# A change to a kernel

A Trainium2 kernel in raw Bass. Each change is traced through the code before it is run; then its result is given, and at the end why.

## The inputs

From the reference program:

~~~python
kernel_name = 'mk_seq_preln_d4_jaxref_r8_d32b67'
~~~

The reference program's inputs, by name, type and shape:

~~~text
L0_attn_hidden_states: float32 [2, 1024, 128]
L0_attn_w_attn: float32 [128, 384]
L0_attn_b_attn: float32 [384]
L0_attn_w_proj: float32 [128, 128]
L0_attn_b_proj: float32 [128]
L0_ffn_w_gate: int32 [384, 128]
L0_ffn_w_up: int32 [384, 128]
L0_ffn_w_down: int32 [128, 384]
L1_attn_Wq: float32 [128, 128]
L1_attn_bq: float32 [128]
L1_attn_Wk: float32 [128, 128]
L1_attn_bk: float32 [128]
L1_attn_Wv: float32 [128, 128]
L1_attn_bv: float32 [128]
L1_ffn_base_W: float32 [128, 128]
L1_ffn_base_b: float32 [128]
L1_ffn_shared_A: float32 [16, 128]
L1_ffn_shared_B: float32 [128, 16]
L1_ffn_routed_A: float32 [6, 16, 128]
L1_ffn_routed_B: float32 [6, 128, 16]
L1_ffn_router_W: float32 [6, 128]
L1_ffn_router_b: float32 [6]
L2_attn_Wq: float32 [128, 128]
L2_attn_bq: float32 [128]
L2_attn_Wk: float32 [128, 128]
L2_attn_bk: float32 [128]
L2_attn_Wv: float32 [128, 128]
L2_attn_bv: float32 [128]
L2_attn_Wo: float32 [128, 128]
L2_attn_bo: float32 [128]
L2_ffn_gate_w: float32 [128, 8]
L2_ffn_w1: float32 [8, 128, 256]
L2_ffn_b1: float32 [8, 256]
L2_ffn_w2: float32 [8, 256, 128]
L2_ffn_b2: float32 [8, 128]
L2_ffn_ln_g: float32 [8, 128]
L2_ffn_ln_b: float32 [8, 128]
L3_attn_W_qkv: float32 [128, 3072]
L3_attn_RF: float32 [16, 64, 64]
L3_attn_W_out: float32 [1024, 128]
L3_attn_b_out: float32 [128]
L3_ffn_gate_w: float32 [8, 128]
L3_ffn_w1: float32 [8, 512, 128]
L3_ffn_w2: float32 [8, 128, 512]
L3_ffn_w3: float32 [8, 512, 128]
~~~

## The kernel

This version passes the check below. Parts that the changes do not touch are left out, as marked.

~~~python
import collections
import itertools
from contextlib import ExitStack
import numpy as np
import concourse.bass as bass
from concourse import mybir
F32 = mybir.dt.float32
BF16 = mybir.dt.bfloat16
F32R = mybir.dt.float32r
I32 = mybir.dt.int32
ALU = mybir.AluOpType
ACT = mybir.ActivationFunctionType
AX = mybir.AxisListType
P = 128
B, S, D = 2, 1024, 128
T = B * S
NT = T // P
CH = 512
NC = T // CH
TPC = CH // P
LN_EPS = 1e-5
class Part:
    def __init__(self, ready, tensor=None, vector=None, scalar=None, gpsimd=None, sync=None,
                 before_norm=None, bias=None, early=True):
        self.ready, self.before_norm, self.bias, self.early = ready, before_norm or {}, bias, early
        self.tensor, self.vector, self.scalar, self.gpsimd, self.sync = tensor, vector, scalar, gpsimd, sync
class Norm:
    def __init__(self, nc, m, k, before, biased, counted):
# ... lines 29 to 34 stand in the diff
        return NC * self.k + c + 1
    def biased_value(self, c):
        return NC * self.biased + c + 1
# ... lines 38 to 43 left out
    def loads(self, n):
        area = self.k % 2
        self.m.loads[area] += n
        return self.m.loaded[area], 16 * self.m.loads[area]
    def done(self, c):
        return NC * self.counted + c + 1
    def after(self, dve, c):
        self.statistics(dve, c)
        if c and self.early:
            self.normalise(dve, c - 1)
    def vector(self, dve):
        while self.counted_stats < NC:
            self.statistics(dve, self.counted_stats)
        while self.counted_xn < NC:
            self.normalise(dve, self.counted_xn)
    def statistics(self, dve, c):
        nc, m = self.nc, self.m
        assert c == self.counted_stats
        self.counted_stats += 1
        dve.wait_ge(*self.before.ready[c])
        for t in range(c * TPC, (c + 1) * TPC):
            last = nc.vector.bn_stats(m.stats[:, t, :], m.x[:, t, :])
        last.then_inc(m.ln_var, 1)
        dve.wait_ge(m.ln_var, 2 * self.value(c) - 1)
        for t in range(c * TPC, (c + 1) * TPC):
            last = nc.vector.bn_aggr(m.meanvar[:, t, :], m.stats[:, t, :])
        last.then_inc(m.ln_var, 1)
    def normalise(self, dve, c):
        nc, m = self.nc, self.m
        self.counted_xn += 1
        dve.wait_ge(m.ln_rstd, 2 * self.value(c))
        for t in range(c * TPC, (c + 1) * TPC):
            last = nc.vector.tensor_scalar(m.xn[:, t, :], m.x[:, t, :], m.meanvar[:, t, 0:1],
                                           m.rstd[:, t:t + 1], ALU.subtract, ALU.mult)
        last.then_inc(m.ln_xn, 1)
    def gpsimd(self, pool, bias):
        nc, m = self.nc, self.m
        if self.k == 0:
            pool.wait_ge(m.set_up, 2)
# ... lines 83 to 88 left out
        for c in range(NC):
            if self.split:
                cs = slice(c * CH, (c + 1) * CH)
                high, low = self.split
                pool.wait_ge(m.x_high_set, self.split_value(c))
                nc.gpsimd.tensor_tensor(low[:, cs], m.xnT[:, cs], high[:, cs].bitcast(F32), ALU.subtract).then_inc(m.x_low_set, 1)
            if bias is not None and not self.bias_late:
                self.add_bias(pool, bias, c)
# ... lines 97 to 113 stand in the diff
            if n >= len(self.banks):
                pe.wait_ge(m.ln_xnT, self.value(n - len(self.banks)))
            for j in range(TPC):
                last = nc.tensor.transpose(m.ps[:, self.banks[n % len(self.banks)], j * P:(j + 1) * P], m.xn[:, n * TPC + j, :], m.ident[:, :])
            last.then_inc(m.ln_turned, 1)
            self.turned += 1
# ... lines 120 to 122 left out
    def copy_xnT(self, act, c):
        nc, m = self.nc, self.m
        while self.copied < min(c + 1, NC):
            n = self.copied
            act.wait_ge(m.ln_turned, self.value(n))
            nc.scalar.activation(m.xnT[:, n * CH:(n + 1) * CH], m.ps[:, self.banks[n % len(self.banks)], :], ACT.Copy).then_inc(m.ln_xnT, 1)
            if self.split:
                act.wait_ge(m.ln_xnT, self.value(n))
                nc.scalar.activation(self.split[0][:, n * CH:(n + 1) * CH], m.xnT[:, n * CH:(n + 1) * CH], ACT.Copy).then_inc(m.x_high_set, 1)
            self.copied += 1
def l0_attn(nc, m, A, sem, sb, norm):
    H, HD, PAD, GH = 16, 8, 32, 4
# ... lines 135 to 137 left out
    QC = S // CH
    SLOTS_Q, SLOTS_K = (0, 0, 0, 1, 1, 2), (0, 1, 2, 1, 0, 0)
    RUNS = [[(0, 0, 1, 3), (1, 3, 1, 2), (2, 5, 1, 1)], [(0, 0, 1, 1), (0, 4, 1, 2), (1, 1, 2, 2), (2, 2, 1, 1)]]
# ... lines 141 to 144 left out
    BUFS, RING, LAG = 3, 6, 3
# ... lines 146 to 148 left out
    log_high, log_low = (m.rounded.take(f"l0a_log_{n}", [P, S], F32R) for n in ("high", "low"))
# ... lines 150 to 152 left out
    bqk = sb("l0a_bqk", [P, 2])
    bv = sb("l0a_bv", [P, D])
    weight = sb("l0a_weight", [P, S])
    identb = sb("l0a_identb", [P, P], BF16)
    before = sb("l0a_before", [P, CH + P], BF16)
    parts = sb("l0a_parts", [P, 3, 2, 2 * CH], BF16)
    vones = sb("l0a_vones", [P, NT, H, HD + 1])
    qs = sb("l0a_qs", [P, BUFS, 2, S], BF16)
    ks = sb("l0a_ks", [P, BUFS, 2, S], BF16)
    negmax = sb("l0a_negmax", [P, 2, GH, TB])
    negrest = sb("l0a_negrest", [P, GH, TPC])
    logw = sb("l0a_logw", [P, S])
    masked = sb("l0a_masked", [P, S])
    nrest = sb("l0a_nrest", [P, GH, TB])
# ... lines 167 to 172 stand in the diff
    o = m.xn
# ... lines 174 to 180 stand in the diff
    stack_in = [sem(f"l0a_stack_in{n}") for n in range(BUFS)]
    mrows_in = [sem(f"l0a_mrows_in{n}") for n in range(BUFS)]
    a_mm, max_set, nsplit, nparts_set, n_turned, mrows_set = (sem(f"l0a_{n}") for n in ("a_mm", "max_set", "nsplit", "nparts_set", "n_turned", "mrows_set"))
# ... lines 184 to 188 left out
    GROUPS = [(qc, kt) for qc in range(QC) for kt in range(TB - 1, TPC * qc - 1, -1)]
    NG = len(GROUPS)
    LAST = [max(n for n, g in enumerate(GROUPS) if g[0] == qc) for qc in range(QC)]
# ... lines 192 to 194 left out
    def probs(g):
        i = g % RING
        return m.xnT[:, :].rearrange("p (h n) -> p h n", h=GH) if i == 0 else ring[:, i - 1, :, :]
# ... lines 198 to 262 left out
    BANK, FREED, EXPS = {}, {}, {}
    def rounds():
# ... lines 265 to 274 left out
        for what, u, n in schedule():
# ... lines 276 to 283 left out
            if what == "turn_num":
                freed[what, u, n] = (o_set, u * QC + n + 1)
        for k, job in enumerate(jobs):
# ... lines 287 to 297 stand in the diff
            sp.dma_start(before[:, at:at + P], A["L0_attn_before"][:, half, :]).then_inc(w_in, 16)
        ones = A["L0_attn_tail"][STACKED:LONG, :].unsqueeze(1).broadcast_to([LONG - STACKED, 2, S])
        for buf in range(BUFS):
            for e in range(2):
                sp.dma_start(ks[HALF * e + STACKED:HALF * e + LONG, buf, :, :], ones).then_inc(tails_in, 16)
        for c in range(NC):
            for j in range(2):
# ... lines 305 to 315 stand in the diff
            if u + 2 < UNITS:
                stack(sp, u + 2)
    def maxima(sp, u):
        sp.wait_ge(mrows_set, u + 1)
        for h in range(GH):
            rows = qs[HALF * (h % 2) + STACKED:HALF * (h % 2) + LONG, u % BUFS, h // 2, :]
            sp.dma_start(rows, mrows[3 * h:3 * h + 3, u % 2, :]).then_inc(mrows_in[u % BUFS], 16)
    def stack(sp, u):
        b, g = divmod(u, G)
        sp.wait_ge(parts_out[b], OUT)
        if u >= BUFS:
            sp.wait_ge(s_mm, 2 * HALVES * (u - BUFS + 1))
        for j, to in enumerate((qs, ks)):
            src = scratch[j].rearrange("s (r h) t -> (s r) h t", h=H)
            for e in range(2):
                first = g * GH + e
                sp.dma_start(to[HALF * e:HALF * e + STACKED, u % BUFS, :, :],
                             src[:, first:first + 3:2, b * S:(b + 1) * S]).then_inc(stack_in[u % BUFS], 16)
    STACK, OUT = 16 * 4, 16 * QC * (len(RUNS[0]) + len(RUNS[1]))
# ... lines 335 to 343 left out
        nc.gpsimd.tensor_tensor(e, e, weight[:, at:at + k].unsqueeze(1).broadcast_to([P, 2, k]), ALU.mult).then_inc(weighed, 1)
    def set_ones(pool):
# ... lines 346 to 351 stand in the diff
        nc.gpsimd.tensor_scalar(logw[:, :], logw[:, :], 1 / SCALE, None, ALU.mult).then_inc(log_steps, 1)
        nc.gpsimd.tensor_scalar(masked[:, :], weight[:, :], 0.0, -1e30, ALU.is_le, ALU.mult).then_inc(log_steps, 1)
        pool.wait_ge(log_steps, 4)
# ... lines 355 to 367 stand in the diff
                n = 2 * c + j
                if n >= 4:
                    pe.wait_ge(rest_set, n - 3)
# ... lines 371 to 374 left out
                mm = nc.tensor.matmul(m.ps[:, 4, t % TPC * P:(t % TPC + 1) * P], m.xnT[:, t * P:(t + 1) * P], w[:, 2, :], start=True, stop=True)
            mm.then_inc(v_mm, 1)
# ... lines 377 to 382 stand in the diff
            return BANK[job]
        def scores_by_query(u, n):
            kind, i, pair = PIECES[n]
            k = u * NP + n
            if n == 0:
                pe.wait_ge(stack_in[u % BUFS], STACK * (u // BUFS + 1))
            wd = piece_width(n)
            first = S - wd if kind == "far" else i * P
            for e in range(2):
# ... lines 392 to 394 left out
                nc.tensor.matmul(m.ps[:, (2 * k + e) % MAX_BANKS, 0:wd], qs[rows, u % BUFS, pair, i * P:(i + 1) * P],
                                      ks[rows, u % BUFS, pair, first:first + wd], start=True, stop=True).then_inc(a_mm, 1)
# ... lines 397 to 402 left out
        def scores_by_key(u, at):
# ... lines 404 to 406 left out
            if n == 0 and p == 0:
                pe.wait_ge(mrows_in[u % BUFS], 16 * GH * (u // BUFS + 1))
# ... lines 409 to 429 left out
        def times_v(u, n):
# ... lines 431 to 437 left out
            if kt == TB - 1:
                if u * QC + qc:
                    pe.wait_ge(num_out, u * QC + qc)
# ... lines 441 to 446 left out
        def turn_numerators(u, qc):
# ... lines 448 to 450 left out
            for j in range(TPC):
                mm = nc.tensor.transpose(m.ps[:, bank, j * P:(j + 1) * P], numT[:, k % 2, j * P:(j + 1) * P], m.ident[:, :])
# ... lines 453 to 458 left out
        for c in range(NC):
            pe.wait_ge(o_set, min(UNITS * QC, (c // QC + 1) * G * QC))
            for j in range(TPC):
                mm = nc.tensor.transpose(m.ps[:, c, j * P:(j + 1) * P], o[:, c * TPC + j, :], m.ident[:, :])
# ... lines 463 to 466 left out
                mm = nc.tensor.matmul(m.ps[:, c, j * P:(j + 1) * P], oT[:, j * P:(j + 1) * P], wo[:, :], start=True, stop=True)
            mm.then_inc(y_mm, 1)
# ... lines 469 to 490 stand in the diff
        act.wait_ge(log_steps, 5)
        nc.scalar.activation(log_high, logw[:, :], ACT.Copy).then_inc(log_steps, 1)
        def exp(u, at):
            n, p = at
# ... lines 495 to 500 stand in the diff
                act.wait_ge(s_mm, 2 * h + e + 1)
                nc.scalar.activation(probs(g)[:, 2 * p + e, 0:wd], m.ps[:, BANK[h, e], 0:wd], ACT.Exp, scale=SCALE).then_inc(exps, 1)
        def take_numerators(u, qc):
            k = u * QC + qc
# ... lines 505 to 507 left out
            nc.scalar.activation(numT[:, k % 2, :], m.ps[:, 7, :], ACT.Copy).then_inc(num_out, 1)
        def take_maxima(u, _):
            act.wait_ge(n_turned, u + 1)
            bank = m.ps[:, BANK["turn_max", u, 0], :].bitcast(BF16)
            nc.scalar.activation(mrows[:, u % 2, :], bank[0:GH * 3, :], ACT.Copy).then_inc(mrows_set, 1)
# ... lines 513 to 516 left out
        for c in range(NC):
# ... lines 518 to 520 left out
            nc.scalar.activation(oT, m.ps[:, c, :], ACT.Copy).then_inc(oT_set, 1)
    def vector(dve, after):
        def left_of_high(n):
            c = n // 2
            cs = slice(c % 2 * CH, (c % 2 + 1) * CH)
            dve.wait_ge(high_set, n + 1)
# ... lines 527 to 547 stand in the diff
        def maximum(u, n):
            kind, i, pair = PIECES[n]
            k = u * NP + n
# ... lines 551 to 562 left out
        def split_maxima(u, _):
# ... lines 564 to 570 left out
            nc.vector.tensor_tensor(nrest[:, :, :], mine, part(0), ALU.subtract).then_inc(nsplit, 1)
# ... lines 572 to 574 left out
            nc.vector.tensor_tensor(part(2), nrest[:, :, :], part(1), ALU.subtract).then_inc(nparts_set, 1)
        def divide(u, qc):
# ... lines 577 to 579 left out
            turned = m.ps[:, BANK["turn_num", u, qc], :].rearrange("p (t h e) -> p t h e", h=GH, e=PAD)
            r = rec[:, k % 2, :].rearrange("p (t h) -> p t h", h=GH)
            nc.vector.reciprocal(r, turned[:, :, :, HD]).then_inc(rec_set, 1)
            dve.wait_ge(rec_set, k + 1)
            t0 = b * TB + qc * TPC
            nc.vector.tensor_tensor(o[:, t0:t0 + TPC, g * GH * HD:(g + 1) * GH * HD].rearrange("p t (h e) -> p t h e", e=HD),
                                    turned[:, :, :, 0:HD], r.unsqueeze(3).broadcast_to([P, TPC, GH, HD]), ALU.mult).then_inc(o_set, 1)
# ... lines 587 to 596 left out
    m.spent += [(p_mm, 2 * NC), (high_set, 2 * NC), (rest_set, 2 * NC), (mid_set, 2 * NC), (low_set, 2 * NC), (v_mm, NC), (v_set, NC),
                (a_mm, 2 * NP * UNITS), (max_set, 2 * NP * UNITS), (nparts_set, UNITS), (n_turned, UNITS), (mrows_set, UNITS),
                (s_mm, 2 * HALVES * UNITS), (weighed, POOL_COUNT[-1]), (pv_mm, NG * UNITS), (num_out, QC * UNITS),
                (num_turned, QC * UNITS), (rec_set, QC * UNITS), (o_set, QC * UNITS), (o_turned, NC), (oT_set, NC), (y_mm, NC), (v_ones, 2),
                (cleared, 1), (nsplit, 3 * UNITS), (tails_in, 16 * 2 * BUFS), (log_steps, 7)]
# ... lines 602 to 608 stand in the diff
    SCALE = 1.0 / 127.0
    m.rounded.fresh()
    x_high, x_low = norm.split_xnT()
# ... lines 612 to 616 left out
    w_in, w_all = norm.loads(1)
# ... lines 618 to 623 left out
    def widen(act):
        act.wait_ge(w_in, w_all)
        nc.scalar.activation(w_up[:, :, :], wi[:, 0:2, :], ACT.Copy).then_inc(w_set, 1)
        nc.scalar.activation(w_down[:, :], wi[:, 2, :], ACT.Copy, scale=SCALE * SCALE).then_inc(w_set, 1)
    def tensor(pe):
        def gates(c):
            norm.wait_xnT(pe, c)
            cs = slice(c * CH, (c + 1) * CH)
            for f in range(FT):
# ... lines 633 to 635 left out
                for half in range(2):
                    out, lhsT = m.ps[:, 2 * (s % 2) + half, :], w_up[:, half, f * P:(f + 1) * P]
                    nc.tensor.matmul(out, lhsT, x_high[:, cs], start=True, stop=False)
                    nc.tensor.matmul(out, lhsT, x_low[:, cs], start=False, stop=True).then_inc(up_done, 1)
# ... lines 640 to 659 left out
    def vector(dve, after):
        def add(c):
            dve.wait_ge(down_done, c + 1)
            xs = m.x[:, c * TPC:(c + 1) * TPC, :]
            nc.vector.tensor_tensor(xs, m.ps[:, 4 + c % 2, :].rearrange("p (j d) -> p j d", d=D), xs, ALU.add).then_inc(x_done, 1)
            after(dve, c)
        for c in range(NC):
            for f in range(FT):
                s = c * FT + f
                dve.wait_ge(up_done, 2 * s + 2)
                dve.wait_ge(sg_done, s + 1)
                nc.vector.tensor_tensor(hT[:, c % 2, f, :], m.ps[:, 2 * (s % 2) + 1, :], sg[:, s % 2, :], ALU.mult).then_inc(h_done, 1)
            if c:
                add(c - 1)
        add(NC - 1)
    return Part([(x_done, norm.done(c)) for c in range(NC)], tensor=tensor, vector=vector, scalar=scalar, sync=sync,
                before_norm={"scalar": widen})
def l1_attn(nc, m, A, sem, sb, norm):
    H, HD = 16, 8
# ... lines 679 to 686 left out
    bias = sb("l1a_bias", [P, 5, D])
# ... lines 688 to 693 left out
    w_in, w_all = norm.loads(8)
# ... lines 695 to 699 left out
    def sync(sp):
# ... lines 701 to 705 left out
        sp.dma_start(bias[:, 0, :], A["L1_attn_bkv"][0:1, :].broadcast_to([P, D])).then_inc(w_in, 16)
        sp.dma_start(bias[:, 1, :], A["L1_attn_bkv"][1:2, :].broadcast_to([P, D])).then_inc(w_in, 16)
        sp.dma_start(bias[:, 4, :], A["L1_attn_bkv"][1:2, :].broadcast_to([P, D])).then_inc(w_in, 16)
    def widen(dve):
        dve.wait_ge(w_in, w_all)
# ... lines 711 to 713 left out
    def rotate(pe):
        pe.wait_ge(w_in, w_all)
# ... lines 716 to 720 left out
    def take_rotated(act):
        act.wait_ge(rot_mm, 1)
        nc.scalar.activation(w[:, 2:4, :].rearrange("p a b -> p (a b)"), m.ps[:, 0, 0:2 * P], ACT.Copy)
        nc.scalar.activation(bias[:, 2:4, :].rearrange("p a b -> p (a b)"), m.ps[:, 0, 2 * P:4 * P], ACT.Copy).then_inc(rot_set, 1)
# ... lines 725 to 739 left out
    def vector(dve, after):
        count = [0]
        def then(ins):
            ins.then_inc(step, 1)
            count[0] += 1
            dve.wait_ge(step, count[0])
        for n, t in enumerate(ORDER):
            dve.wait_ge(mm_done, n + 1)
            dst, k, b0 = (kv0[:, t, :, :], 2, 0) if t < HB else (qkv1[:, t - HB, :, :], 3, 2)
            nc.vector.tensor_tensor(dst, m.ps[:, n % 4, 0:k * D].rearrange("p (a d) -> p a d", d=D), bias[:, b0:b0 + k, :],
                                    ALU.add).then_inc(taken, 1)
        for half in range(2):
            dve.wait_ge(taken, 8 * half + 8)
            hs = slice(half * TPC, (half + 1) * TPC)
            q1, k1, v1 = (qkv1[:, hs, j, :] for j in range(3))
            k0, v0 = (kv0[:, hs, j, :] for j in range(2))
            tile = lambda a: a.rearrange("p (t d) -> p t d", d=D)
            heads = lambda a: a.rearrange("p (g e) -> p g e", e=HD)
            nc.vector.tensor_tensor(tile(prod[:, 0, :]), q1, k0, ALU.mult)
            then(nc.vector.tensor_tensor(tile(prod[:, 1, :]), q1, k1, ALU.mult))
            then(nc.vector.tensor_reduce(sc[:, :, :].rearrange("p a b -> p (a b)"),
                                         prod[:, :, :].rearrange("p a (g e) -> p (a g) e", e=HD), AX.X, ALU.add))
            then(nc.vector.tensor_tensor(mx[:, :], sc[:, 0, :], sc[:, 1, :], ALU.max))
            then(nc.vector.tensor_tensor(sc[:, :, :], sc[:, :, :], mx[:, :].unsqueeze(1).broadcast_to([P, 2, TPC * H]), ALU.subtract))
            x0 = m.x[:, hs, :]
            x1 = m.x[:, HB + half * TPC:HB + (half + 1) * TPC, :]
            nc.vector.scalar_tensor_tensor(out=x0, in0=v0, scalar=0.5, in1=x0, op0=ALU.mult, op1=ALU.add).then_inc(x_done, 1)
            after(dve, half)
            dve.wait_ge(exps, half + 1)
            then(nc.vector.scalar_tensor_tensor(out=tot[:, :], in0=ex[:, 0, :], scalar=1.0, in1=ex[:, 1, :], op0=ALU.add, op1=ALU.add))
            then(nc.vector.reciprocal(tot[:, :], tot[:, :]))
            then(nc.vector.tensor_tensor(ex[:, :, :], ex[:, :, :], tot[:, :].unsqueeze(1).broadcast_to([P, 2, TPC * H]), ALU.mult))
            weight = lambda j: ex[:, j, :].rearrange("p (t h) -> p t h", h=H).unsqueeze(3).broadcast_to([P, TPC, H, HD])
            split = lambda a: a.rearrange("p t (h e) -> p t h e", e=HD)
            part = lambda j: prod[:, j, :].rearrange("p (t h e) -> p t h e", h=H, e=HD)
            then(nc.vector.tensor_tensor(part(0), split(v0), weight(0), ALU.mult))
            then(nc.vector.tensor_tensor(part(1), split(v1), weight(1), ALU.mult))
            then(nc.vector.tensor_tensor(prod[:, 0, :], prod[:, 0, :], prod[:, 1, :], ALU.add))
            then(nc.vector.tensor_tensor(x1, x1, tile(prod[:, 0, :]), ALU.add))
            assert count[0] == STEPS * (half + 1)
        after(dve, 2)
        after(dve, 3)
    return Part([(x_done, 1), (x_done, 2), (step, STEPS), (step, 2 * STEPS)], tensor=tensor, vector=vector, scalar=scalar, sync=sync,
                before_norm={"vector": widen, "tensor": rotate, "scalar": take_rotated})
def l1_ffn(nc, m, A, sem, sb, norm):
# ... lines 785 to 797 left out
    w_in, w_all = norm.loads(4)
    filled = sem("l1f_filled")
    h_mm, step, exps = sem("l1f_h_mm"), sem("l1f_step"), sem("l1f_exps")
    h_set, turned, hT_set = sem("l1f_h_set"), sem("l1f_turned"), sem("l1f_hT_set")
# ... lines 802 to 806 left out
    def tensor(pe):
        pe.wait_ge(w_in, w_all)
# ... lines 809 to 815 left out
        for c in range(NC + 1):
            if c < NC:
# ... lines 818 to 822 left out
                mm.then_inc(turned, 1)
# ... lines 824 to 834 left out
    def scalar(act):
# ... lines 836 to 838 left out
        for c in range(NC):
            act.wait_ge(turned, c + 1)
            if c >= 2:
                act.wait_ge(y_mm, c - 1)
            nc.scalar.activation(hT[:, c % 2, :], m.ps[0:HID, 4 + c % 2, :], ACT.Copy).then_inc(hT_set, 1)
    STEP_D = 3 + RANK_STEPS
    def vector(dve, after):
        count = [0]
        def then(ins):
            ins.then_inc(step, 1)
            count[0] += 1
            dve.wait_ge(step, count[0])
        L = r.logits
        then(nc.vector.memset(L[:, :, E:EP], -3e38))
        dve.wait_ge(w_in, w_all)
        hview = lambda c: m.ps[:, c, 0:TPC * W].rearrange("p (j w) -> p j w", w=W)
        for c in range(NC):
            dve.wait_ge(h_mm, c + 1)
            ts = slice(c * TPC, (c + 1) * TPC)
            nc.vector.tensor_copy(h[:, ts, E * R:HID], hview(c)[:, :, E * R:HID])
            ins = nc.vector.tensor_tensor(L[:, ts, 0:E], hview(c)[:, :, HID:W], rb[:, :].unsqueeze(1).broadcast_to([P, TPC, E]), ALU.add)
            if c == NC - 1:
                then(ins)
        ranks(nc, then, m, r, EP)
        bc = lambda a: a.unsqueeze(2).broadcast_to([P, NT, EP])
        then(nc.vector.tensor_tensor(e_[:, :, :], L[:, :, :], bc(r.first[:, :]), ALU.subtract))
        then(nc.vector.tensor_tensor(sel_[:, :, :], r.is_first[:, :, :], r.is_second[:, :, :], ALU.add))
        assert STEP_D <= count[0], count[0]
        dve.wait_ge(exps, 1)
        then(nc.vector.tensor_reduce(z[:, :], e_[:, :, :], AX.X, ALU.add))
        then(nc.vector.reciprocal(z[:, :], z[:, :]))
        then(nc.vector.tensor_tensor(sel_[:, :, :], sel_[:, :, :], e_[:, :, :], ALU.mult))
        then(nc.vector.tensor_tensor(sel_[:, :, :], sel_[:, :, :], bc(z[:, :]), ALU.mult))
        then(nc.vector.tensor_reduce(tot[:, :], sel_[:, :, :], AX.X, ALU.add))
        then(nc.vector.tensor_scalar(tot[:, :], tot[:, :], 1e-6, None, ALU.add))
        then(nc.vector.reciprocal(tot[:, :], tot[:, :]))
        then(nc.vector.tensor_tensor(wte[:, :, :], sel_[:, :, :], bc(tot[:, :]), ALU.mult))
        for c in range(NC):
            ts = slice(c * TPC, (c + 1) * TPC)
            for j in range(TPC):
                t = c * TPC + j
                ins = nc.vector.tensor_tensor(h[:, t, 0:E * R].rearrange("p (e r) -> p e r", r=R),
                                              hview(c)[:, j, 0:E * R].rearrange("p (e r) -> p e r", r=R),
                                              wte[:, t, 0:E].unsqueeze(2).broadcast_to([P, E, R]), ALU.mult)
            ins.then_inc(h_set, 1)
        for c in range(NC):
            dve.wait_ge(y_mm, c + 1)
            dve.wait_ge(m.biased, norm.biased_value(c))
            xs = m.x[:, c * TPC:(c + 1) * TPC, :]
            nc.vector.tensor_tensor(xs, m.ps[:, 6 + c % 2, :].rearrange("p (j d) -> p j d", d=D), xs, ALU.add).then_inc(x_done, 1)
            after(dve, c)
    return Part([(x_done, norm.done(c)) for c in range(NC)], tensor=tensor, vector=vector, scalar=scalar, sync=sync, bias="L1_ffn_base_b")
def l2_attn(nc, m, A, sem, sb, norm):
    H, HD = 16, 8
    G = H // 4
    PAD = 32
# ... lines 895 to 898 left out
    bqk = sb("l2a_bqk", [P, 2])
    bv = sb("l2a_bv", [P, D])
# ... lines 901 to 916 left out
    norm.bias_late = True
    w_in, w_all = norm.loads(6)
# ... lines 919 to 925 left out
    def sync(sp):
        sp.dma_start(w[:, :, :], A["L2_attn_w"]).then_inc(w_in, 16)
        sp.dma_start(wo[:, :], A["L2_attn_wo"]).then_inc(w_in, 16)
        sp.dma_start(bqk[:, :], A["L2_attn_bqk"]).then_inc(w_in, 16)
        sp.dma_start(bv[:, :], A["L2_attn_bv"].broadcast_to([P, D])).then_inc(w_in, 16)
        sp.dma_start(causal[:, :], A["causal"]).then_inc(w_in, 16)
        sp.dma_start(hmask[:, :], A["hmask"]).then_inc(w_in, 16)
    def clear(pool):
        pool.wait_ge(w_in, w_all)
# ... lines 935 to 949 left out
    def tensor(pe):
        pe.wait_ge(w_in, w_all)
        for c in range(NC):
            norm.wait_xnT(pe, c)
            cs = slice(c * CH, (c + 1) * CH)
            for j in range(2):
# ... lines 956 to 958 left out
                nc.tensor.matmul(m.ps[:, n % 4, :], w[:, j, :], m.xnT[:, cs], start=True, stop=True).then_inc(p_mm, 1)
# ... lines 960 to 1031 left out
    def scalar(act):
        for n in range(2 * NC):
# ... lines 1034 to 1038 left out
            nc.scalar.activation(pos[:, n % 2, :], m.ps[:, n % 4, :], ACT.Relu, bias=bqk[:, n % 2:n % 2 + 1]).then_inc(expd_set, 1)
        for c in range(NC):
            act.wait_ge(k_turned, c + 1)
            nc.scalar.activation(ktok[:, c * TPC:(c + 1) * TPC, :].rearrange("p t d -> p (t d)"), m.ps[:, 5, :], ACT.Copy).then_inc(ktok_set, 1)
        def oT_copy(c):
            act.wait_ge(o_turned, c + 1)
            nc.scalar.activation(oT[:, :], m.ps[:, 6, :], ACT.Copy).then_inc(oT_set, 1)
        for t in range(NT):
# ... lines 1047 to 1049 left out
            nc.scalar.activation(numT[:, t % 2, :], m.ps[:, 4, :], ACT.Copy).then_inc(n_out, 1)
# ... lines 1051 to 1053 left out
    def vector(dve, after):
        def lower(n):
# ... lines 1056 to 1058 left out
            nc.vector.tensor_scalar(low[:, n % 2, :], m.ps[:, n % 4, :], bqk[:, n % 2:n % 2 + 1], 0.0, ALU.add, ALU.min).then_inc(lowered, 1)
        dve.wait_ge(w_in, w_all)
        nc.vector.tensor_reduce(own[:, :], hmask[:, :].rearrange("p (g j) -> p j g", j=4), AX.X, ALU.add).then_inc(own_set, 1)
        lower(0)
        for n in range(2 * NC):
            if n + 1 < 2 * NC:
                lower(n + 1)
            if n % 2:
# ... lines 1067 to 1070 left out
                nc.vector.tensor_tensor(vpad[:, ts, :, 0:HD], m.ps[:, 4, :].rearrange("p (t h e) -> p t h e", h=H, e=HD),
                                        bv[:, :].rearrange("p (h e) -> p h e", e=HD).unsqueeze(1).broadcast_to([P, TPC, H, HD]), ALU.add).then_inc(v_set, 1)
# ... lines 1073 to 1090 left out
        def divide(t):
            dve.wait_ge(n_turned, t + 1)
            turned = m.ps[:, 5, :].rearrange("p (h e) -> p h e", e=PAD)
            nc.vector.tensor_scalar(den[:, t % 2, :], turned[:, :, HD], 1e-6, None, ALU.add).then_inc(den_set, 1)
# ... lines 1095 to 1115 left out
    return Part([(x_done, norm.done(c)) for c in range(NC)], tensor=tensor, vector=vector, scalar=scalar, gpsimd=gpsimd, sync=sync,
                before_norm={"gpsimd": clear}, bias="L2_attn_bo", early=False)
def l2_ffn(nc, m, A, sem, sb, norm):
# ... lines 1119 to 1147 left out
    w_in = [sem(f"l2f_w_in{u}") for u in range(2)]
    logits, step, exps = sem("l2f_logits"), sem("l2f_step"), sem("l2f_exps")
    wte_set, turned, wteT_set, lnb_mm, lnb_added = (sem(f"l2f_{n}") for n in ("wte_set", "turned", "wteT_set", "lnb_mm", "lnb_added"))
# ... lines 1151 to 1166 left out
    def tensor(pe):
# ... lines 1168 to 1173 left out
        def up(n):
            e, c = divmod(n, NC)
            cs = slice(c * CH, (c + 1) * CH)
# ... lines 1177 to 1180 left out
            for f in range(FT):
# ... lines 1182 to 1185 left out
                nc.tensor.matmul(out, w1_low[:, e % 2, fs], x_high[:, cs], start=False, stop=True).then_inc(up_done, 1)
# ... lines 1187 to 1203 left out
        def turn_weights():
            pe.wait_ge(wte_set, 1)
            for c in range(NC):
# ... lines 1207 to 1210 left out
                mm.then_inc(turned, 1)
# ... lines 1212 to 1390 left out
def l3_attn(nc, m, A, sem, sb, norm):
# ... lines 1392 to 1416 left out
    recip, high, rest = (phik[:, n // 2, n % 2 * CH:(n % 2 + 1) * CH] for n in range(3))
    norm.banks = (7,)
    w_in, w_all = norm.loads(8)
# ... lines 1420 to 1445 left out
    def before_norm(pe):
        pe.wait_ge(w_in, w_all)
# ... lines 1448 to 1452 left out
    def tensor(pe):
# ... lines 1454 to 1482 left out
        def turn_s(b):
            pe.wait_ge(s_out, B)
# ... lines 1485 to 1530 left out
        def finish(c):
            pe.wait_ge(n_rec, N_REC * (c + 1))
            pe.wait_ge(tail_act, 2 * (c // (NC // B)) + 2)
# ... lines 1534 to 1558 left out
    def scalar(act):
        for n in range(4):
            act.wait_ge(prod, n + 1)
            nc.scalar.activation(wrf_high[:, 4 * n:4 * n + 4, :].rearrange("p a b -> p (a b)"), m.ps[:, n, :], ACT.Copy).then_inc(prod_high, 1)
    def low_products(dve):
        dve.wait_ge(w_in, w_all)
        nc.vector.tensor_copy(sel[:, :, :], sel_in).then_inc(sel_set, 1)
        for n in range(4):
            dve.wait_ge(prod_high, n + 1)
            flat = lambda a: a[:, 4 * n:4 * n + 4, :].rearrange("p a b -> p (a b)")
            nc.vector.tensor_tensor(flat(wrf_low), m.ps[:, n, :], flat(wrf_high).bitcast(F32), ALU.subtract).then_inc(prod_low, 1)
    def scalar_main(act):
# ... lines 1571 to 1589 left out
        def tail_copy(b, dst, n):
            act.wait_ge(tail_mm, n)
            nc.scalar.activation(dst.rearrange("p (a b) c -> p a (b c)", a=2), m.ps[:, 6:8, :], ACT.Copy).then_inc(tail_act, 1)
# ... lines 1593 to 1604 left out
    def vector(dve, after):
# ... lines 1606 to 1612 left out
        def reciprocals(c, step):
# ... lines 1614 to 1622 left out
            elif step == 5:
                dve.wait_ge(n_rec, done + 4)
                nc.vector.tensor_copy(high.bitcast(F32R), recip).then_inc(n_rec, 1)
                nc.vector.tensor_scalar(rest, recip, rows[:, 1:2], None, ALU.mult).then_inc(n_rec, 1)
            elif step == 6:
# ... lines 1628 to 1630 left out
                nc.vector.scalar_tensor_tensor(out=rn[:, c % 2, :], in0=high, scalar=rows[:, 0:1], in1=rest, op0=ALU.mult, op1=ALU.add).then_inc(n_rec, 1)
# ... lines 1632 to 1653 left out
    return Part([(x_done, norm.done(c)) for c in range(NC)], tensor=tensor, vector=vector, scalar=scalar_main, sync=sync,
                before_norm={"tensor": before_norm, "scalar": scalar, "vector": low_products}, bias="L3_attn_b_out")
def l3_ffn(nc, m, w_dram, gate_dram, sem, sb, sb_late, norm):
# ... lines 1657 to 1662 left out
    RING = 4
# ... lines 1664 to 1701 left out
    w_in = sem("l3f_w_in")
# ... lines 1703 to 1709 left out
    turned, xgT_set, up_done, sg_done, h_done, down_done, y_set = (m.again() for _ in range(7))
# ... lines 1711 to 1745 left out
    def gpsimd(pool):
        def gather(s):
            if s >= RING:
                pool.wait_ge(*turned(s - RING + 1))
# ... lines 1750 to 1763 left out
    def tensor(pe):
# ... lines 1765 to 1784 left out
        def turn(s):
# ... lines 1786 to 1788 left out
            nc.tensor.transpose(m.ps[:, 6 + s % 2, 0:P], xg[:, s % RING, :], m.ident[:, :]).then_inc(turned.sem, 1)
# ... lines 1790 to 1820 left out
    def scalar(act):
# ... lines 1822 to 1828 left out
        for s in range(TILES):
# ... lines 1830 to 1839 left out
            nc.scalar.activation(y[:, s % RING, :], m.ps[:, 4 + s % 2, 0:D], ACT.Copy).then_inc(y_set.sem, 1)
    TB = NX // 4
    def vector(dve, after):
# ... lines 1843 to 1851 left out
        def distances():
            nc.vector.tensor_tensor(d1[:, :, :], bc(r.first[:, :]), L[:, :, :], ALU.subtract).then_inc(shifted.sem, 1)
# ... lines 1854 to 1929 left out
        def copy_turned(s):
            dve.wait_ge(*turned(s + 1))
# ... lines 1932 to 1967 left out
    r.logits, r.is_first, r.is_second, r.tmp, r.rest = (
        sb(f"{name}_{n}", [P, NT, E]) for n in ("logits", "is_first", "is_second", "tmp", "rest"))
# ... lines 1970 to 1988 left out
BIASES = ["L0_attn_b_proj", "L1_ffn_base_b", "L2_attn_bo", "L3_attn_b_out"]
# ... lines 1990 to 1995 left out
        self.sem, self.spent = sem, spent
# ... lines 1997 to 2015 left out
def program(nc, A, out, parts):
    with ExitStack() as ctx:
        def sb(name, shape, dt=F32):
            return ctx.enter_context(nc.sbuf_tensor(name, shape, dt))
        def sem(name):
            return ctx.enter_context(nc.semaphore(name))
        m = Memory()
        m.ps = ctx.enter_context(nc.psum_tensor("ps", [P, 8, 512], F32))
# ... lines 2024 to 2029 left out
        m.ident = sb("ident", [P, P])
        m.descending = sb("descending", [P, 8])
        m.stats = sb("stats", [P, NT, 6])
        m.meanvar = sb("meanvar", [P, NT, 2])
        m.vareps = sb("vareps", [P, NT])
# ... lines 2035 to 2041 stand in the diff
        m.biased, m.x_done = sem("biased"), sem("x_done")
        m.ln_xn, m.ln_turned, m.ln_xnT = sem("ln_xn"), sem("ln_turned"), sem("ln_xnT")
# ... lines 2044 to 2047 left out
        m.bias_of = {name: m.bias[:, n, :] for n, name in enumerate(BIASES)}
# ... lines 2049 to 2052 left out
        start = Part([(m.x_in[c], 16) for c in range(NC)])
        built = []
        for k, name in enumerate(parts):
            sb = arenas[k % 2].fresh()
            norm = Norm(nc, m, k, built[-1][1] if built else start, sum(p.bias is not None for _, p in built),
                        sum(p.ready[0][0] is m.x_done for _, p in built))
# ... lines 2059 to 2076 left out
            built.append((norm, part))
        last = built[-1][1]
        following = {id(a): b for (a, _), (b, _) in zip(built, built[1:])}
        def after(norm):
            return following[id(norm)].after if id(norm) in following else lambda dve, c: None
        block = ctx.enter_context(nc.Block())
        @block.sync
        def _(sp):
# ... lines 2085 to 2091 stand in the diff
                sp.dma_start(m_bias, A[name].broadcast_to([P, D])).then_inc(m.consts_in, 16)
            for k, (norm, part) in enumerate(built):
                if k >= 2:
                    for c in range(NC):
                        sp.wait_ge(*built[k - 2][1].ready[c])
# ... lines 2097 to 2099 left out
            for c in range(NC):
                sp.wait_ge(*last.ready[c])
                sp.dma_start(out_view[:, c * TPC:(c + 1) * TPC, :], m.x[:, c * TPC:(c + 1) * TPC, :]).then_inc(m.out_written, 16)
            sp.wait_ge(m.out_written, 16 * NC)
        @block.tensor
        def _(pe):
            for norm, part in built:
                if "tensor" in part.before_norm:
                    part.before_norm["tensor"](pe)
                if part.tensor:
                    part.tensor(pe)
        @block.vector
        def _(dve):
# ... lines 2113 to 2119 stand in the diff
            for norm, part in built:
                if "scalar" in part.before_norm:
                    part.before_norm["scalar"](act)
                part.scalar(act)
        @block.gpsimd
        def _(pool):
            nc.gpsimd.memset(m.xn1[:, :, D:D + 1], 1.0).then_inc(m.set_up, 1)
            nc.gpsimd.memset(m.power[:, :], -0.5).then_inc(m.set_up, 1)
            for norm, part in built:
                if "gpsimd" in part.before_norm:
                    part.before_norm["gpsimd"](pool)
                norm.gpsimd(pool, m.bias_of.get(part.bias))
# ... lines 2132 to 2155 left out
    before = np.where(np.tril(np.ones((P, P)), -1) > 0, -1e30, 0)
# ... lines 2157 to 2212 left out
def kernel(**inputs):
# ... lines 2214 to 2217 left out
    A = {k[3:]: nc.dram_tensor(k, v.shape, mybir.dt.from_np(v.dtype), kind="ExternalInput").ap() for k, v in arrays.items()}
    A["scratch"] = nc.dram_tensor("scratch", (2, 6, P, T), BF16, kind="Internal").ap()
# ... lines 2220 to 2223 left out
~~~

## The check

Each version is built for the chip and then run in the instruction-level simulator with its race detector on. The run must end, and the outputs must be finite and agree with the reference within bounds. A version can fail by a data race, a semaphore race, a deadlock, NaN or inf, wrong values, a read of memory that it has not written, or a refusal by the build. The simulator fills memory that was never written with NaN and refuses most reads of bytes that still belong to an earlier tile.

## Change 1, to the kernel above

~~~diff
--- before.py
+++ after.py
@@ -29,6 +29,7 @@
         self.nc, self.m, self.k, self.before, self.biased, self.counted = nc, m, k, before, biased, counted
         self.early = before.early
         self.banks, self.bias_late = (6, 7), False
+        self.inside = False
         self.split, self.splits_before = None, m.splits
         self.counted_stats = self.counted_xn = self.turned = self.copied = 0
     def value(self, c):
@@ -97,17 +98,17 @@
     def add_bias(self, pool, bias, c):
         nc, m = self.nc, self.m
         if c == 0 and self.k == 0:
-            pool.wait_ge(m.consts_in, 16 * (2 + len(BIASES)))
+            pool.wait_ge(m.consts_in, 16 * (1 + len(BIASES)))
         xs = m.x[:, c * TPC:(c + 1) * TPC, :]
         pool.wait_ge(m.ln_xn, self.value(c))
         nc.gpsimd.tensor_tensor(xs, xs, bias.unsqueeze(1).broadcast_to([P, TPC, D]), ALU.add).then_inc(m.biased, 1)
     def wait_xnT(self, pe, c):
         nc, m = self.nc, self.m
-        if self.turned == 0:
+        if self.turned == 0 and self.k == 0:
+            pe.wait_ge(m.set_up, 2)
+            pe.wait_ge(m.ident_in, 16)
+        elif self.turned == 0:
             pe.wait_ge(*self.before.ready[NC - 1])
-            if self.k == 0:
-                pe.wait_ge(m.set_up, 2)
-                pe.wait_ge(m.consts_in, 16 * (2 + len(BIASES)))
         while self.turned < min(c + 2, NC):
             n = self.turned
             pe.wait_ge(m.ln_xn, self.value(n))
@@ -167,6 +168,7 @@
     nparts = sb("l0a_nparts", [P, 2, TB, GH * 3], BF16)
     mrows = sb("l0a_mrows", [GH * 3, 2, S], BF16)
     ring = sb("l0a_ring", [P, RING - 1, GH, CH])
+    parts_of = [parts, ring[:, 2:4, :, :].rearrange("p a h n -> p (a h n)")[:, 0:6 * CH].bitcast(BF16).rearrange("p (a j n) -> p a j n", a=3, j=2)]
     numT = sb("l0a_numT", [P, 2, CH])
     rest = numT
     rec = sb("l0a_rec", [P, 2, TPC * GH])
@@ -174,7 +176,9 @@
     oT = numT[:, 0, :]
     scratch = A["scratch"]
     parts_out = [sem(f"l0a_parts_out{b}") for b in range(B)]
-    w_in, w_all = norm.loads(8)
+    first_in = sem("l0a_first_in")
+    w_in, w_all = norm.loads(5)
+    norm.inside, norm.bias_late = True, True
     v_ones, cleared, tails_in = sem("l0a_v_ones"), sem("l0a_cleared"), sem("l0a_tails_in")
     p_mm, high_set, rest_set, mid_set, low_set = (sem(f"l0a_{n}") for n in ("p_mm", "high_set", "rest_set", "mid_set", "low_set"))
     v_mm, v_set = sem("l0a_v_mm"), sem("l0a_v_set")
@@ -287,11 +291,12 @@
             if k >= 4:
                 FREED[job] = freed[jobs[k - 4]]
     rounds()
+    def first_loads(sp):
+        sp.dma_start(w[:, :, :], A["L0_attn_w"]).then_inc(first_in, 16)
+        sp.dma_start(bqk[:, :], A["L0_attn_bqk"]).then_inc(first_in, 16)
+        sp.dma_start(bv[:, :], A["L0_attn_bv"].broadcast_to([P, D])).then_inc(first_in, 16)
     def sync(sp):
-        sp.dma_start(w[:, :, :], A["L0_attn_w"]).then_inc(w_in, 16)
         sp.dma_start(wo[:, :], A["L0_attn_wo"]).then_inc(w_in, 16)
-        sp.dma_start(bqk[:, :], A["L0_attn_bqk"]).then_inc(w_in, 16)
-        sp.dma_start(bv[:, :], A["L0_attn_bv"].broadcast_to([P, D])).then_inc(w_in, 16)
         sp.dma_start(weight[:, :], A["L0_attn_weight"]).then_inc(w_in, 16)
         sp.dma_start(identb[:, :], A["L0_attn_ident"]).then_inc(w_in, 16)
         for half, at in enumerate((0, CH)):
@@ -305,11 +310,12 @@
                 sp.wait_ge(low_set, 2 * c + j + 1)
                 for part, slot, step, n in RUNS[j]:
                     dst = scratch[j, slot:slot + step * (n - 1) + 1:step, :, c * CH:(c + 1) * CH].rearrange("s f t -> f s t")
-                    src = parts[:, part, j, c % 2 * CH:(c % 2 + 1) * CH].unsqueeze(1).broadcast_to([P, n, CH])
+                    src = parts_of[c // QC][:, part, j, c % 2 * CH:(c % 2 + 1) * CH].unsqueeze(1).broadcast_to([P, n, CH])
                     sp.dma_start(dst, src).then_inc(parts_out[c // QC], 16)
             if c == QC - 1:
-                for u in range(BUFS):
-                    stack(sp, u)
+                stack(sp, 0)
+        for u in range(1, BUFS):
+            stack(sp, u)
         maxima(sp, 0)
         for u in range(1, UNITS):
             maxima(sp, u)
@@ -346,6 +352,7 @@
         nc.gpsimd.memset(before[:, P:CH], 0.0).then_inc(v_ones, 1)
         nc.gpsimd.memset(vones[:, :, :, HD:HD + 1], 1.0).then_inc(v_ones, 1)
     def gpsimd(pool):
+        pool.wait_ge(low_set, 2 * QC)
         pool.wait_ge(w_in, w_all)
         nc.gpsimd.tensor_scalar(logw[:, :], weight[:, :], 1e-30, None, ALU.max).then_inc(log_steps, 1)
         pool.wait_ge(log_steps, 2)
@@ -355,13 +362,15 @@
         nc.gpsimd.tensor_tensor(logw[:, :], logw[:, :], masked[:, :], ALU.add).then_inc(log_steps, 1)
         pool.wait_ge(log_steps, 6)
         nc.gpsimd.tensor_tensor(log_low, logw[:, :], log_high.bitcast(F32), ALU.subtract).then_inc(log_steps, 1)
+        for c in range(NC):
+            norm.add_bias(pool, m.bias_of["L0_attn_b_proj"], c)
         for u in range(UNITS):
             for n in range(NG):
                 for p in range(2):
                     if u * HALVES + 2 * n + p in BY_POOL:
                         weigh(pool, u, n, p)
     def tensor(pe):
-        pe.wait_ge(w_in, w_all)
+        pe.wait_ge(first_in, 16 * 3)
         for c in range(NC):
             norm.wait_xnT(pe, c)
             for j in range(2):
@@ -377,6 +386,7 @@
         pe.wait_ge(rest_set, 2 * NC)
         pe.wait_ge(v_set, NC)
         pe.wait_ge(tails_in, 16 * 2 * BUFS)
+        pe.wait_ge(w_in, w_all)
         def free_bank(job):
             if job in FREED:
                 pe.wait_ge(*FREED[job])
@@ -469,22 +479,18 @@
     def scalar(act):
         def high(n):
             cs = slice(n // 2 % 2 * CH, (n // 2 % 2 + 1) * CH)
-            if n == 2 * QC:
-                act.wait_ge(parts_out[0], OUT)
             norm.copy_xnT(act, n // 2 + 1)
             act.wait_ge(p_mm, n + 1)
-            nc.scalar.activation(parts[:, 0, n % 2, cs], m.ps[:, n % 4, :], ACT.Identity, bias=bqk[:, n % 2:n % 2 + 1]).then_inc(high_set, 1)
+            nc.scalar.activation(parts_of[n // 2 // QC][:, 0, n % 2, cs], m.ps[:, n % 4, :], ACT.Identity, bias=bqk[:, n % 2:n % 2 + 1]).then_inc(high_set, 1)
         def mid(n):
             cs = slice(n // 2 % 2 * CH, (n // 2 % 2 + 1) * CH)
             act.wait_ge(rest_set, n + 1)
-            nc.scalar.activation(parts[:, 1, n % 2, cs], rest[:, n % 2, :], ACT.Copy).then_inc(mid_set, 1)
+            nc.scalar.activation(parts_of[n // 2 // QC][:, 1, n % 2, cs], rest[:, n % 2, :], ACT.Copy).then_inc(mid_set, 1)
         high(0)
         for n in range(2 * NC):
-            if n + 1 < 2 * NC and n + 1 != 2 * QC:
+            if n + 1 < 2 * NC:
                 high(n + 1)
             mid(n)
-            if n + 1 == 2 * QC:
-                high(n + 1)
         act.wait_ge(log_steps, 1)
         nc.scalar.activation(logw[:, :], logw[:, :], ACT.Ln).then_inc(log_steps, 1)
         nc.scalar.activation(identr, m.ident[:, :], ACT.Copy)
@@ -495,6 +501,8 @@
             g = u * NG + n
             h = 2 * g + p
             wd = width(n)
+            if g == 3 and p == 0:
+                act.wait_ge(parts_out[B - 1], OUT)
             if g >= RING:
                 act.wait_ge(pv_mm, g - RING + 1)
             for e in range(2):
@@ -527,21 +535,29 @@
             if n >= 2:
                 dve.wait_ge(low_set, n - 1)
             nc.vector.scalar_tensor_tensor(out=rest[:, n % 2, :], in0=m.ps[:, n % 4, :], scalar=bqk[:, n % 2:n % 2 + 1],
-                                           in1=parts[:, 0, n % 2, cs], op0=ALU.add, op1=ALU.subtract).then_inc(rest_set, 1)
+                                           in1=parts_of[c // QC][:, 0, n % 2, cs], op0=ALU.add, op1=ALU.subtract).then_inc(rest_set, 1)
+        norm.statistics(dve, 0)
+        norm.statistics(dve, 1)
+        norm.normalise(dve, 0)
+        norm.normalise(dve, 1)
         left_of_high(0)
         for n in range(2 * NC):
             c = n // 2
             cs = slice(c % 2 * CH, (c % 2 + 1) * CH)
             if n + 1 < 2 * NC and n + 1 != 2 * QC:
                 left_of_high(n + 1)
+            if n in (1, 3):
+                norm.statistics(dve, n // 2 + QC)
             if n % 2:
                 dve.wait_ge(v_mm, c + 1)
                 dve.wait_ge(v_ones, 2)
                 nc.vector.tensor_tensor(vones[:, c * TPC:(c + 1) * TPC, :, 0:HD], m.ps[:, 4, :].rearrange("p (t h e) -> p t h e", h=H, e=HD),
                                         bv[:, :].rearrange("p (h e) -> p h e", e=HD).unsqueeze(1).broadcast_to([P, TPC, H, HD]), ALU.add).then_inc(v_set, 1)
             dve.wait_ge(mid_set, n + 1)
-            nc.vector.tensor_tensor(parts[:, 2, n % 2, cs], rest[:, n % 2, :], parts[:, 1, n % 2, cs], ALU.subtract).then_inc(low_set, 1)
+            nc.vector.tensor_tensor(parts_of[c // QC][:, 2, n % 2, cs], rest[:, n % 2, :], parts_of[c // QC][:, 1, n % 2, cs], ALU.subtract).then_inc(low_set, 1)
             if n + 1 == 2 * QC:
+                norm.normalise(dve, QC)
+                norm.normalise(dve, QC + 1)
                 left_of_high(n + 1)
         dve.wait_ge(m.ln_xnT, norm.value(NC - 1))
         nc.vector.memset(m.ps[:, 7, :], 0.0).then_inc(cleared, 1)
@@ -602,7 +618,7 @@
     m.spent += [(stack_in[n], STACK * len(range(n, UNITS, BUFS))) for n in range(BUFS)]
     m.spent += [(mrows_in[n], 16 * GH * len(range(n, UNITS, BUFS))) for n in range(BUFS)]
     return Part([(x_done, norm.done(c)) for c in range(NC)], tensor=tensor, vector=vector, scalar=scalar, gpsimd=gpsimd, sync=sync,
-                before_norm={"gpsimd": set_ones}, bias="L0_attn_b_proj")
+                before_norm={"gpsimd": set_ones, "sync": first_loads}, bias="L0_attn_b_proj")
 def l0_ffn(nc, m, A, sem, sb, norm):
     F = 384
     FT = F // P
@@ -2035,7 +2051,7 @@
         m.rstd = sb("rstd", [P, NT])
         m.power = sb("power", [P, NT])
         m.bias = sb("bias", [P, len(BIASES), D])
-        m.consts_in, m.x_in, m.set_up, m.out_written = sem("consts_in"), [sem(f"x_in{c}") for c in range(NC)], sem("set_up"), sem("out_written")
+        m.consts_in, m.ident_in, m.x_in, m.set_up, m.out_written = sem("consts_in"), sem("ident_in"), [sem(f"x_in{c}") for c in range(NC)], sem("set_up"), sem("out_written")
         m.ln_var, m.ln_rstd = sem("ln_var"), sem("ln_rstd")
         m.loaded, m.loads = [sem("loaded0"), sem("loaded1")], [0, 0]
         m.splits, m.x_high_set, m.x_low_set = 0, sem("x_high_set"), sem("x_low_set")
@@ -2085,7 +2101,10 @@
             x_view = A["x"].rearrange("(t p) d -> p t d", p=P)
             for c in range(NC):
                 sp.dma_start(m.x[:, c * TPC:(c + 1) * TPC, :], x_view[:, c * TPC:(c + 1) * TPC, :]).then_inc(m.x_in[c], 16)
-            sp.dma_start(m.ident[:, :], A["ident"]).then_inc(m.consts_in, 16)
+                if c == 0:
+                    sp.dma_start(m.ident[:, :], A["ident"]).then_inc(m.ident_in, 16)
+                if c == 1 and "sync" in built[0][1].before_norm:
+                    built[0][1].before_norm["sync"](sp)
             sp.dma_start(m.descending[:, :], A["descending"]).then_inc(m.consts_in, 16)
             for n, name in enumerate(BIASES):
                 m_bias = m.bias[:, n, :]
@@ -2113,7 +2132,8 @@
             for norm, part in built:
                 if "vector" in part.before_norm:
                     part.before_norm["vector"](dve)
-                norm.vector(dve)
+                if not norm.inside:
+                    norm.vector(dve)
                 part.vector(dve, after(norm))
         @block.scalar
         def _(act):
~~~

### Trace

**Step 1. The diff, hunk by hunk.**
- `Norm`: new flag `inside = False`.
- `add_bias`: the `consts_in` threshold goes from 2 to 1 plus `len(BIASES)`.
- `wait_xnT`: for k = 0 it waits `set_up` 2 and `ident_in` 16. The wait on `before.ready[NC - 1]` is kept only for k > 0.
- `parts_of`: batch 1's parts now live in `ring[:, 2:4]`, bitcast to BF16.
- Loads: `first_in` is new, `norm.loads(5)` replaces 8, and `inside` and `bias_late` are set.
- `first_loads` issues w, bqk and bv. `sync` loses those three.
- Parts DMAs read `parts_of[c // QC]`. `stack(sp, 0)` stays at c = 1; stacks 1 and 2 move after the loop.
- `gpsimd`: waits `low_set` 4 first and adds the bias itself.
- `tensor`: waits `first_in` 48, and `w_in` later.
- `scalar`: the `parts_out[0]` wait and the deferral of `high(4)` are gone. `exp` waits `parts_out[1]` at g = 3.
- `vector`: statistics and normalise calls are interleaved with the splitting.
- `before_norm` gains "sync"; the semaphore `ident_in` is new; the sync block reorders loads; the vector block skips `norm.vector` when `inside`.

**Step 2. Thresholds of the loads.**
`consts_in` now receives `descending` plus four biases, 5 × 16 = 80, which equals 16 * (1 + 4). `ident_in` receives one DMA and its wait is 16. `first_in` receives three and its wait is 48. `w_in` keeps wo, weight, identb and two `before` halves, five in all, matching `loads(5)`. Does anything read bqk or bv before it lands? ScalarE reads bqk after `p_mm` and VectorE reads bv after `v_mm`, both signalled by a PE that waited `first_in`. These counts close.

**Step 3. The shape and bytes of `parts_of[1]`.**
`ring[:, 2:4]` holds 2 × 4 × 512 = 4096 F32 per partition. The first 3072 become 6144 BF16, and a = 3, j = 2 leaves n = 1024, the same as `parts`. Who else writes these bytes? `probs(g)` uses `ring[i - 1]` with i = g % 6, so indices 2 and 3 belong to g = 3 and g = 4. ScalarE's first exp of g = 3 waits `parts_out[B - 1]` at OUT, a full count covering all batch 1 DMAs, and g = 4 follows on the same engine. VectorE's reads of these parts precede `low_set`, which those DMAs wait on. The overlay is guarded.

**Step 4. The bias addition.**
It writes m.x chunk c after `ln_xn` reaches value(c), and statistics for c came before normalise on VectorE, so reads of x are over. `norm.gpsimd` skips its own call because `bias_late` is True. No double addition appears.

**Step 5. The start of the VectorE stream.**
S = 1024 and CH = 512, so QC = 2, and NC = 4. With k = 0, value(c) = c + 1. The stream is statistics(0), statistics(1), normalise(0), normalise(1). Each normalise waits `ln_rstd` at 2(c + 1); the GpSimd lines that raise it are left out. Granting they run as soon as `ln_var` permits, `ln_xn` becomes 2. Then comes `left_of_high(0)`, waiting `high_set` 1.

**Step 6. PE, first trip.**
c = 0: `wait_xnT` runs `while self.turned < min(c + 2, NC)`, so turned goes 0, 1, with waits `ln_xn` 1 and 2, both met. The projections raise `p_mm` to 1 and 2, and the V matmuls follow with `v_mm`. The ACT side: `high(0)` calls `copy_xnT(act, 1)`, copying chunks 0 and 1, and `high(1)` calls the same. `high_set` reaches 2. VectorE at n = 0 performs `left_of_high(1)`, then waits `mid_set` 1, and `low_set` becomes 1. All engines progress.

**Step 7. PE, second trip.**
c = 1: `wait_xnT(pe, 1)` has min(3, 4) = 3, so it must turn chunk 2 before returning. The line `pe.wait_ge(m.ln_xn, self.value(n))` asks for `ln_xn` >= 3. Only after it returns does the `for j in range(2)` body issue projections 2 and 3, raising `p_mm` to 3 and 4. Who raises `ln_xn` to 3? Only normalise(2).

**Step 8. Where normalise(2) stands.**
The code has `if n + 1 == 2 * QC: norm.normalise(dve, QC)`, so it runs at n = 3, after `low_set` 4. Can VectorE reach n = 3 meanwhile? At n = 1 the test `n + 1 < 2 * NC and n + 1 != 2 * QC` is 2 < 8 and 2 != 4, so `left_of_high(2)` is called, and its line `dve.wait_ge(high_set, n + 1)` asks for 3. That stands before `norm.statistics(dve, 2)` at n = 1 too.

**Step 9. Whether ScalarE can supply `high_set` 3.**
ScalarE runs `high(1)`, `mid(0)`, then `high(2)`. `high(2)` calls `copy_xnT(act, 2)`, which waits `ln_turned` at value(2) = 3, raised by PE's transpose of chunk 2, and then waits `p_mm` 3. Both sit behind PE's wait on `ln_xn` 3. The loop is closed: PE needs normalise(2), VectorE stands at `high_set` 3, and ScalarE needs PE.

**Step 10. A possible escape.**
Could another caller do normalise(2)? `norm.vector(dve)` is skipped by `if not norm.inside`. `Norm.after` is called only for the norm that follows another part, through `following`, and this norm is the first. In the old text all four chunks were normalised by `norm.vector` before `part.vector`, so the lookahead of two chunks never met this. The omitted lines cannot remove a wait already printed. No escape is visible. Values at the stop: `ln_xn` 2, `ln_turned` 2, `p_mm` 2, `high_set` 2.

**Step 11. Remaining places.**
GpSimd's norm work would wait for statistics(2), then for `low_set` 4, and sync for `low_set` 3; all of these are stuck as consequences. `stack(sp, 0)` at c = 1 is not reached. The batch 1 first part write would come later still. No earlier access looks unordered: the transposes wait for `ident_in` and `ln_xn`, and the copies wait for `ln_turned`.

**Step 12. Weighing.**
Construction looks legal: the views match in size and the new storage is an overlay. The certain fault is the three-engine cycle at PE's c = 1, independent of timing. Nothing met before it is faulty in the printed lines. The forecast is a deadlock.

Verdict before the run: it deadlocks (chance of passing: 4 in 100).

### Result

The version deadlocked.

~~~text
DeadlockException: Deadlock detected!
simulate(): machine quiescent with 21 timeline(s) still parked — deadlock:
  core 0 I-11837: parked on SemWait { wait: SyncWait { sync_type: semaphore, id: 117, ant_name: Some("ln_turned"), wait_mode: sem_ge_imm, wait_value: Some(3), wait_reg: None }, receive_overhead_ns: 8 }
  core 0 I-13920: parked on SemWait { wait: SyncWait { sync_type: semaphore, id: 108, ant_name: Some("ln_var"), wait_mode: sem_ge_imm, wait_value: Some(6), wait_reg: None }, receive_overhead_ns: 35 }
[cut]
~~~

## Trying a fix

Steps 7 to 9 found it: ScalarE's `ln_turned` 3 is the wait in `high(2)`, and `ln_var` 6 is GpSimd's likely wait for `statistics(2)`. The message is cut there. Each late chunk must be normalised before VectorE's next wait on ScalarE, chunk 3 before `mid_set` 4 too.

~~~diff
--- before.py
+++ after.py
@@ -545,8 +545,9 @@
             c = n // 2
             cs = slice(c % 2 * CH, (c % 2 + 1) * CH)
+            if n in (1, 3):
+                norm.statistics(dve, n // 2 + QC)
+                norm.normalise(dve, n // 2 + QC)
             if n + 1 < 2 * NC and n + 1 != 2 * QC:
                 left_of_high(n + 1)
-            if n in (1, 3):
-                norm.statistics(dve, n // 2 + QC)
             if n % 2:
                 dve.wait_ge(v_mm, c + 1)
@@ -557,6 +558,4 @@
             nc.vector.tensor_tensor(parts_of[c // QC][:, 2, n % 2, cs], rest[:, n % 2, :], parts_of[c // QC][:, 1, n % 2, cs], ALU.subtract).then_inc(low_set, 1)
             if n + 1 == 2 * QC:
-                norm.normalise(dve, QC)
-                norm.normalise(dve, QC + 1)
                 left_of_high(n + 1)
         dve.wait_ge(m.ln_xnT, norm.value(NC - 1))
~~~

`ln_xn` reaches 3 before VectorE waits `high_set` 3, and 4 before it waits `mid_set` 4, which stands behind ScalarE's `high(4)` and PE's turn of chunk 3. Each chunk is still counted once, and the new `ln_rstd` waits need only statistics already issued. The remaining risk is a fault hidden behind the deadlock: the `ring` overlay, the later `w_in` wait or the late bias, parts of which rest on left-out lines. Chance of passing: 82 in 100.

The patched version passed the check.

The pass confirms that the cycle is gone and shows no further fault; the patched version was not run on a chip. The patch cures the fault. It gives up part of the planned order: chunks 2 and 3 are normalised ahead of batch 0's last low parts, not after `low_set` 4. "must be normalised" holds only for the other engines' order as it stands. For chunk 2, PE's `min(c + 2, NC)` and ScalarE's `norm.copy_xnT(act, n // 2 + 1)` in `high` each ask for it too early, so changing one of them alone leaves a cycle. With chunk 2 normalised early, moving `high(4)` behind `mid(3)` is another way to mend the cycle of chunk 3. Normalising chunk 3 early was not tested alone. The reading of `ln_var` 6 rests on left-out lines.

## Why change 1 failed

An engine's stream holds at an unmet wait, so an increment that stands behind the wait cannot help to meet it; this follows from the order of the printed code. In the passing kernel `norm.vector` normalised all four chunks before `part.vector`, which covered PE's lookahead. A chip would hang too, since the Trainium skill's page on debugging hangs names unsatisfiable semaphore waits as a cause.

The trace in hindsight. The forecast was right, by the real cause. Steps 7 to 9 decided it, and their counts hold: `ln_xn` 2, `high_set` 2 and `p_mm` 2 at the stop. Step 11 is false in "sync for `low_set` 3": `low_set` stands at 1, because the write for n = 1 comes after `left_of_high(2)`, so sync is held at c = 0, j = 1 on 2. Step 5 rested on left-out GpSimd lines; the parked `ln_var` wait for 6 agrees with its reading that this work follows the statistics. The trace did not name the second cycle, by the code alone: ScalarE's `high(4)` stands ahead of `mid(3)` and needs chunk 3, which the change normalised only after VectorE's wait for `mid_set` 4. The patched version normalises chunk 3 before that wait. The guards on the `ring` overlay were not reached in the failing run; the patched version keeps them and passed.

To carry over. When a producer's work (here the normalisation) is moved from before a pipelined loop to inside it, check every lookahead on the other engines (here `min(c + 2, NC)`, `high(n + 1)` and `norm.copy_xnT(act, n // 2 + 1)`) against the trip in which the producer now signals.
